# A change to a kernel

A Trainium2 kernel in raw Bass. Each change is traced through the code before it is run; then its result is given, and at the end why.

## The inputs

The reference program's inputs, by name, type and shape:

~~~text
x: float32 [16, 128, 256]
ctx_1024: float32 [16, 128, 256]
mask_BxS2_bf0: bool [16, 128]
L0_attn_ln1_g: float32 [256]
L0_attn_ln1_b: float32 [256]
L0_attn_w_qkv: float32 [256, 768]
L0_attn_b_qkv: float32 [768]
L0_attn_w_out: float32 [256, 256]
L0_attn_b_out: float32 [256]
L0_attn_ln2_g: float32 [256]
L0_attn_ln2_b: float32 [256]
L0_attn_w1: float32 [256, 1024]
L0_attn_b1: float32 [1024]
L0_attn_w2: float32 [1024, 256]
L0_attn_b2: float32 [256]
L0_xattn_Wq: float32 [256, 256]
L0_xattn_bq: float32 [256]
L0_xattn_Wk: float32 [256, 256]
L0_xattn_bk: float32 [256]
L0_xattn_Wv: float32 [256, 256]
L0_xattn_bv: float32 [256]
L0_xattn_Wo: float32 [256, 256]
L0_xattn_bo: float32 [256]
L0_ffn_norm1_w: float32 [256]
L0_ffn_norm2_w: float32 [256]
L0_ffn_wq: float32 [256, 256]
L0_ffn_wk: float32 [256, 256]
L0_ffn_wv: float32 [256, 256]
L0_ffn_wo: float32 [256, 256]
L0_ffn_router_w: float32 [256, 8]
L0_ffn_sh_gate: float32 [256, 512]
L0_ffn_sh_up: float32 [256, 512]
L0_ffn_sh_down: float32 [512, 256]
L0_ffn_e_gate: float32 [8, 256, 512]
L0_ffn_e_up: float32 [8, 256, 512]
L0_ffn_e_down: float32 [8, 512, 256]
L1_attn_WQ: float32 [16, 16, 256]
L1_attn_WK: float32 [16, 16, 256]
L1_attn_WV: float32 [16, 16, 256]
L1_attn_WO: float32 [256, 256]
L1_attn_gamma: float32 [256]
L1_attn_beta: float32 [256]
L1_xattn_Wq: float32 [256, 256]
L1_xattn_bq: float32 [256]
L1_xattn_Wk: float32 [256, 256]
L1_xattn_bk: float32 [256]
L1_xattn_Wv: float32 [256, 256]
L1_xattn_bv: float32 [256]
L1_xattn_Wo: float32 [256, 256]
L1_xattn_bo: float32 [256]
L1_ffn_gate_w: float32 [16, 256]
L1_ffn_gate_b: float32 [16]
L1_ffn_We1: float32 [16, 256, 128]
L1_ffn_be1: float32 [16, 128]
L1_ffn_We2: float32 [16, 128, 256]
L1_ffn_be2: float32 [16, 256]
L1_ffn_We3: float32 [16, 256, 128]
L1_ffn_be3: float32 [16, 128]
L1_ffn_ws1: float32 [256, 256]
L1_ffn_bs1: float32 [256]
L1_ffn_ws2: float32 [256, 256]
L1_ffn_bs2: float32 [256]
L1_ffn_ws3: float32 [256, 256]
L1_ffn_bs3: float32 [256]
~~~

## The kernel

This version passes the check below. Parts that the changes do not touch are left out, as marked.

~~~python
import numpy as np
import concourse.bass as bass
from concourse import mybir
from contextlib import ExitStack
P = 128
D = 256
KC = D // P
NT = 16
H = 16
HD = D // H
HB = 4
NG = H // HB
# ... lines 13 to 22 left out
BRANCH = (ATT0, ATT1)
OUT_BIAS = (ATT0, XATT0, XATT1)
MLP, MOE0, MOE1 = range(3)
F_EXPERTS = {MLP: 2, MOE0: 1, MOE1: 2}
F_CHUNKS = {MLP: 4, MOE0: 4, MOE1: 1}
F_ROUTED = {MLP: 0, MOE0: 8, MOE1: 16}
F_TILES = {MOE0: (2 * NT * P + 8 * (P - 1)) // P, MOE1: (2 * NT * P + 16 * (P - 1)) // P}
# ... lines 30 to 35 stand in the diff
GN = GT * P
VEC = ["ln1_g", "ln1_b", "bq0", "bk0", "ln2_g", "ln2_b", "xbq", "xbk", "n1_w", "n2_w", "gamma",
       "beta", "ybq", "ybk"]
ROW = ["bv0", "bo0", "b2", "xbv", "xbo", "ybv", "ybo"]
C_ID, C_CAUSAL, C_BAND, C_HEAD, C_IOTA, C_CLAMP, C_ZKEYS = 0, 128, 256, 384, 392, 408, 409
# ... lines 41 to 43 left out
def f_cols(f):
    c, gates = F_CHUNKS[f], 1 if f == MLP else 2
    return gates * KC * c * P + c * D + (c * gates if f != MOE0 else 0)
def constants():
# ... lines 48 to 67 left out
    for m, sc in ((0, scale), (1, scale), (2, 1 / scale), (3, 1 / scale)):
        rot[:, 0, 0, m] = (np.cos(ang) * sc).T[pair]
        rot[:, 0, 1, m] = (np.sin(ang) * sc).T[pair] * sign[:, None]
# ... lines 71 to 73 left out
    rot[:, 1, 1, :] = (np.sin(ang).T[pair] * sign[:, None])[:, None]
    g = (1.0 - 2.0 ** (-5.0 - np.arange(H))).astype(np.float32)
    diff = i[None, :] - i[:, None]
    dec = np.exp(np.maximum(diff, 0)[:, None, :].astype(np.float32) * np.log(g)[None, :, None])
# ... lines 78 to 85 stand in the diff
    def back(self, d):
        if isinstance(self.t, int) and self.t < d:
            return Tile(self.l - 1, self.t - d + NT, (self.p + d) % 2) if self.l else None
        return Tile(self.l, self.t - d, (self.p + d) % 2)
# ... lines 90 to 100 left out
def reached(name, tile, k=None):
    per = increments(name, tile.l)
    base = sum(increments(name, l) * NT for l in range(tile.l))
    return tile.t * per + (base + (per if k is None else k))
def build(nc, A):
    f32, f32r, bf16, u32, u8 = mybir.dt.float32, mybir.dt.float32r, mybir.dt.bfloat16, mybir.dt.uint32, mybir.dt.uint8
    i32 = mybir.dt.int32
    ALU, ACT, AX = mybir.AluOpType, mybir.ActivationFunctionType, mybir.AxisListType
    ctx = ExitStack()
    with ctx:
        def sb(name, shape, dt=f32):
            return ctx.enter_context(nc.sbuf_tensor(name, shape, dt))
        x_all = sb("x_all", [P, NT, D])
# ... lines 114 to 138 left out
        def in_turn(*tensors):
            with ExitStack() as scope:
                return [scope.enter_context(nc.sbuf_tensor(name, shape, dt)) for name, shape, dt in tensors]
# ... lines 142 to 157 left out
        act_sb = sb("act_sb", [P, 2, GN])
        pr = sb("pr", [P, NT, 16])
        sc = sb("sc", [P, NT, 16])
# ... lines 161 to 164 left out
        w12 = sb("w12", [P, NT, 4])
        hot = sb("hot", [P, NT, 16])
# ... lines 167 to 198 left out
        with ExitStack() as dense:
            def at_dense(name, shape, dt):
                return dense.enter_context(nc.sbuf_tensor(name, shape, dt))
            fT_lo = at_dense("fT_lo", [P, NT, KC, P], f32r)
            w_raw = at_dense("w_raw", [P, BUFS * f_cols(MOE1)], f32)
# ... lines 204 to 215 stand in the diff
        lg = scratch[:, D + NT * 24:2 * D + NT * 24].rearrange("p (t e) -> p t e", t=NT)
        y_sb = w_odd[:, 0:BUFS * D].rearrange("p (b d) -> p b d", b=BUFS)
        rowT = hT
        w_of = (w_even, w_odd)
        probs = probs_all[:].rearrange("p (g h k) -> p g h k", g=NG, h=HB)
        probsT = probsT_all[:].rearrange("p (g h k) -> p g h k", g=NG, h=HB)
        ps = ctx.enter_context(nc.psum_tensor("ps", [P, 8, 512], f32))
        B_O, B_T, B_QK, B_V = 4, 5, 6, 7
        ident = const[:, C_ID:C_ID + P]
# ... lines 225 to 230 left out
        S = {}
        def sem(name):
            if name not in S:
                S[name] = ctx.enter_context(nc.semaphore(name))
            return S[name]
        for name in ("var1 rstd1 u_norm var2 rstd2 v_norm base_sb uT_out hT_sb qk_out v_out qk_sb swapped km_sb va_sb "
# ... lines 237 to 243 stand in the diff
            if tile is not None:
                eng.wait_ge(S[name], reached(name, tile, k))
        def wait_apart(eng, *waits):
            for name, n in waits:
                eng.wait_ge(S[name], n)
            eng.sem_inc(S["passed"], 1)
        def n_reached(name, f, t, k=None):
            per = {"dve_n": 1}.get(name, 1)
            layers = {"lg_out": (MOE0, MOE1), "lg_sb": (MOE0, MOE1)}.get(name, (MLP, MOE0, MOE1))
            return t * per + NT * per * sum(1 for g in layers if g < f) + (per if k is None else k)
        def pipeline(eng, layers, step):
            first, end = NT * layers[0], NT * (layers[-1] + 1)
# ... lines 256 to 279 left out
        def experts(eng, f, body):
            n, first = F_EXPERTS[f], 2 if f == MOE1 else 1
# ... lines 282 to 290 left out
            for e in range(first + 2 * pairs_, n):
                body(e, e % 2)
        def tiles_before(f, k=0):
            return sum(F_TILES[g] for g in ROUTED if g < f) + k
        def uses_before(f, j, b):
# ... lines 296 to 304 stand in the diff
        def before(f):
            return sum(F_EXPERTS[g] for g in range(f))
        def buffer(f, p):
            return (before(f) + p) % 2
        def high(b, at, n):
            return w_hi[:, b * f_cols(MLP) + at:b * f_cols(MLP) + at + n]
# ... lines 311 to 314 left out
        def units(name, f, e, g, k):
            def per(fl):
                c = F_CHUNKS[fl]
                return {"gate_out": c, "up_out": 0 if fl == MLP else c, "act_done": c, "h_done": 0 if fl == MLP else c,
                        "hi_done": c, "hid_done": c,
                        "down_out": GT, "acc_done": GT}[name]
            base = sum(per(fl) * F_EXPERTS[fl] * GROUPS for fl in range(f))
            return e * (per(f) * GROUPS) + (base + per(f) * g + k)
# ... lines 323 to 333 left out
        def _(sp):
            def load_attention(l):
                sp.dma_start(w_of[l % 2][:], A["w_att"][l]).then_inc(S["w_att%d" % l], 16)
            xv = A["x"].rearrange("s t d -> t s d")
            sp.dma_start(x_all[:, 0:GT, :], xv[:, 0:GT, :]).then_inc(S["x_in0"], 16)
            sp.dma_start(const[:, 0:C_ROT], A["const"][:, 0:C_ROT]).then_inc(S["const_in"], 16)
            sp.dma_start(vecs[:], A["vecs"].rearrange("p (v c) -> p v c", c=KC)).then_inc(S["const_in"], 16)
            load_attention(ATT0)
            sp.dma_start(rows[:], A["rows"].rearrange("a (r d) -> a r d", d=D).to_broadcast([P, len(ROW), D])).then_inc(S["rows_in"], 16)
            for g in range(1, GROUPS):
                sp.dma_start(x_all[:, g * GT:(g + 1) * GT, :], xv[:, g * GT:(g + 1) * GT, :]).then_inc(S["x_in%d" % g], 16)
            sp.dma_start(const[:, C_ROT:C_COLS], A["const"][:, C_ROT:C_COLS]).then_inc(S["late_in"], 16)
            sp.dma_start(router[:], A["router"].rearrange("p (c e) -> p c e", c=KC)).then_inc(S["late_in"], 16)
            sp.dma_start(gate_b[:], A["gate_b"].to_broadcast([P, 16])).then_inc(S["late_in"], 16)
            sp.dma_start(bs2[:], A["be2"][0:1].to_broadcast([P, D])).then_inc(S["late_in"], 16)
            sp.dma_start(pad_u8[:], A["pad"].rearrange("(a s) k -> a s k", a=1).to_broadcast([P, NT, P])).then_inc(S["late_in"], 16)
# ... lines 350 to 373 stand in the diff
            def load_results(f):
                for b in range(BUFS):
                    sp.wait_ge(S["y_out%d" % b], 16 * rounds(f, F_TILES[f], b))
                back = back_dram[f].rearrange("(k t p) d -> p k t d", k=2, p=P)
                for g in range(GROUPS):
                    if g >= 2:
                        sp.wait_ge(S["combined"], (g - 1) * GT)
                    for k in range(2):
                        sp.dma_start(y_back[:, g % 2, k], back[:, k, g * GT:(g + 1) * GT]).then_inc(S["back_in%d" % (g % 2)], 16)
            def store_rows(f):
                to = rows_dram[f].rearrange("(t p) d -> p t d", p=P)
                for g in range(GROUPS):
                    sp.wait_ge(S["n_norm"], n_reached("n_norm", f, (g + 1) * GT - 1))
                    sp.dma_start(to[:, g * GT:(g + 1) * GT], row_of[:, g * GT:(g + 1) * GT]).then_inc(S["rows_out"], 16)
            def load_experts(f):
                def load(e, p):
                    if isinstance(e, int) and e == 0:
                        wait(sp, "x_done", tiles_of(LAST[f], NT - 1))
                    else:
                        sp.wait_ge(S["w_lo_sb"], weights_reached(f, e - 1))
                    src = A["w_f%d" % f]
                    src = src[e] if isinstance(e, int) else src[bass.ds(e, 1)].rearrange("a p n -> (a p) n")
                    sp.dma_start(w_raw[:, 0:f_cols(f)], src).then_inc(S["w_raw_in"], 16)
# ... lines 397 to 402 stand in the diff
                def step(at):
                    if 2 in at and at[2].l in CROSS:
                        wait(sp, "v_out", at[2].back(2))
                        src = A["ctxT"][at[2].t] if isinstance(at[2].t, int) else \
                            A["ctxT"][bass.ds(at[2].t, 1)].rearrange("a p n -> (a p) n")
                        sp.dma_start(ctxT[:, at[2].p].rearrange("p c k -> p (c k)"), src).then_inc(S["ctx_in%d" % at[2].p], 16)
                pipeline(sp, layers, step)
# ... lines 410 to 426 left out
        def _(pool):
# ... lines 428 to 436 left out
            def tables():
                nc.gpsimd.iota(iota_u[:], [[1, P]], base=0, channel_multiplier=0).then_inc(S["tokens_sb"], 1)
                nc.gpsimd.iota(nth_u[:], [[1, 1]], base=1, channel_multiplier=1).then_inc(S["tokens_sb"], 1)
                pool.wait_ge(S["tokens_sb"], 2)
                nc.gpsimd.tensor_copy(iota_all[:], iota_u[:]).then_inc(S["tokens_sb"], 1)
                nc.gpsimd.tensor_copy(nth[:], nth_u[:]).then_inc(S["tokens_sb"], 1)
                nc.gpsimd.memset(chosen[:], 0.0).then_inc(S["tokens_sb"], 1)
                nc.gpsimd.memset(sums[:], 0.0).then_inc(S["tokens_sb"], 1)
                nc.gpsimd.memset(ends[:], 0.0).then_inc(S["tokens_sb"], 1)
                nc.gpsimd.tensor_scalar(steps_of[:], iota, float(P), None, ALU.mult).then_inc(S["tokens_sb"], 1)
                nc.gpsimd.tensor_scalar(tri_bf[:], const[:, C_CAUSAL:C_CAUSAL + P], 0.0, None, ALU.is_lt).then_inc(S["tokens_sb"], 1)
                pool.wait_ge(S["tokens_sb"], 9)
            def fetch(f, j):
                b = j % BUFS
                if j >= BUFS:
                    pool.wait_ge(S["row_out"], tiles_before(f, j - BUFS + 1))
                nc.gpsimd.indirect_dma_start(row_in[:, b], None, rows_dram[f],
                                             bass.IndirectOffsetOnAxis(ap=from_u[:, j:j + 1], axis=0)).then_inc(S["row_in%d" % b], 16)
            def send_back(f, j):
                b = j % BUFS
# ... lines 457 to 462 stand in the diff
                n = F_TILES[f]
                for j in range(BUFS):
                    fetch(f, j)
                for j in range(n):
                    if j + BUFS < n:
                        fetch(f, j + BUFS)
                    if f == MOE0:
                        send_back(f, j)
            def fetch_results():
                for b in range(BUFS):
                    pool.wait_ge(S["y_put%d" % b], 16 * rounds(MOE1, F_TILES[MOE1], b))
                for t in range(NT):
                    if t >= 2 * GT:
                        pool.wait_ge(S["combined"], NT + t - 2 * GT + 1)
                    for k in range(2):
                        nc.gpsimd.indirect_dma_start(y_back[:, t // GT % 2, k, t % GT], None, back_dram[MOE1],
                                                     bass.IndirectOffsetOnAxis(ap=slot_u[:, k, t:t + 1], axis=0)
                                                     ).then_inc(S["got%d" % (t % (2 * GT))], 16)
# ... lines 481 to 489 left out
            def cosines(tile):
                if tile.l in ROTARY:
                    wait(pool, "qk_sb", tile)
                    nc.gpsimd.tensor_tensor(qk_cos[:], qk[:, tile.p], rotation(tile.l)[:, 0], ALU.mult).then_inc(S["pool_m"], 1)
            def keys(tile):
# ... lines 495 to 501 left out
                if tile.l == XATT0:
                    two = tile.back(2)
# ... lines 504 to 508 left out
            def base(tile):
# ... lines 510 to 515 left out
                dst = r_all if tile.l in BRANCH else x_all
# ... lines 517 to 539 left out
            def norm_stage(f):
                def step(at):
                    if 2 in at:
                        t, p = at[2]
                        wait_apart(pool, ("n_var", n_reached("n_var", f, t)))
                        per, eps = (1.0 / D, 1e-6) if f == MOE0 else (1.0, 1e-5)
# ... lines 546 to 556 left out
            def split_weights(f):
                def body(e, p):
# ... lines 559 to 561 left out
                    pool.wait_ge(S["w_hi_sb"], weights_reached(f, e + 1))
                    nc.gpsimd.tensor_tensor(low(b, 0, n), w_raw[:, 0:n], high(b, 0, n).bitcast(f32),
                                            ALU.subtract).then_inc(S["w_lo_sb"], 1)
# ... lines 565 to 569 left out
            pool.wait_ge(S["late_in"], 80)
            pool.wait_ge(S["acc_done"], units("acc_done", MLP, F_EXPERTS[MLP] - 1, GROUPS - 1, GT))
            pipeline(pool, (XATT0, ATT1), step)
            norm_stage(MOE0)
            split_weights(MOE0)
            move_rows(MOE0)
# ... lines 576 to 581 stand in the diff
        def _(pe):
            mm, tr = nc.tensor.matmul, nc.tensor.transpose
            def scores(tile, groups):
                p, last = tile.p, tile.back(1)
# ... lines 586 to 741 left out
            def feed_forward(f):
                n = F_CHUNKS[f]
                def three(out, parts, first, last):
                    for k, (a, b) in enumerate(parts):
                        ins = mm(out, a, b, start=first and k == 0, stop=last and k == 2)
                    return ins
                def up(e, p, g):
# ... lines 749 to 777 left out
                def body(e, p):
                    for g in range(GROUPS):
# ... lines 780 to 784 left out
                        elif not (isinstance(e, int) and e == 0):
                            down(e - 1, 1 - p, GROUPS - 1)
                def origins():
                    n = F_TILES[f]
                    pe.wait_ge(S["row_hot"], 2 * (f - MLP))
                    for bank, table, made in ((0, tile_in, "tile_nth"), (1, slot_tile, "tile_grp")):
                        pe.wait_ge(S[made], f - MLP)
# ... lines 792 to 797 stand in the diff
                    pe.wait_ge(S["scan_done"], f - MLP)
                    out = ps[:, 4, D:2 * D].rearrange("p (t e) -> p t e", e=16)[:, :, 0:n]
                    mm(out, tri_bf[:], chosen[:, FRONT:, 0:n], start=True, stop=False)
                    mm(out, ones_bf[:], sums[:, 1, FRONT - 1:FRONT - 1 + NT, 0:n], start=False, stop=True)
                    mm(ps[:, 5, D:D + n], ones_bf[:], sums[:, 1, FRONT + NT - 1, 0:n], start=True, stop=True).then_inc(S["rank_out"], 1)
                    pe.wait_ge(S["rank_sb"], 2 * (f - MLP))
# ... lines 804 to 806 left out
                experts(pe, f, body)
                n_e = F_EXPERTS[f] - 1
                if f == MOE0:
                    pe.wait_ge(S["hid_done"], units("hid_done", f, n_e, GROUPS - 1, n))
                    origins()
# ... lines 812 to 817 stand in the diff
                pe.wait_ge(S["row_in%d" % at.b], at.round * 16 + 16 * (uses_before(f, 0, at.b) + 1))
                if not at.early:
                    pe.wait_ge(S["rowT_sb"], at.j + tiles_before(f, -1))
                for c in range(KC):
# ... lines 822 to 830 stand in the diff
                        pe.wait_ge(S[free], at.j + tiles_before(f, -1))
                    for fc in range(n):
                        for c in range(KC):
                            col = (which * KC + c) * n * P + fc * P
                            last = mm(ps[:, 2 * which + at.two, fc * P:(fc + 1) * P], w[:, col:col + P], rowT[:, at.two, c, :],
                                      start=c == 0, stop=c == KC - 1)
# ... lines 837 to 843 stand in the diff
                for fc in range(n):
                    last = mm(ps[:, 4 + at.two, 0:D], h_in[:, at.two, fc * P:(fc + 1) * P],
                              w[:, first + fc * D:first + (fc + 1) * D], start=fc == 0, stop=fc == n - 1)
                last.then_inc(S["t_down"], 1)
            def tiles(f):
                n, lag = F_TILES[f], LAG[f]
# ... lines 850 to 870 stand in the diff
            pipeline(pe, (ATT0,), step)
            norm_stage(MLP)
            feed_forward(MLP)
            pe.wait_ge(S["late_in"], 80)
# ... lines 875 to 883 left out
        def _(act):
            def copy(dst, src, scale=None, bias=None):
                if scale is None and bias is None:
                    return nc.scalar.activation(dst, src, ACT.Copy)
                return nc.scalar.activation(dst, src, ACT.Identity, scale=1.0 if scale is None else scale,
                                            bias=0.0 if bias is None else bias)
# ... lines 890 to 970 left out
            def norm_stage(f):
                def step(at):
                    if 0 in at:
# ... lines 974 to 987 left out
                        copy(fT_hi[:, at_tile(t)], hT[:, p:p + 1]).then_inc(S["fT_hi_sb"], 1)
                norm_pipeline(act, step, lambda: high_weights(f, 0, 0, 0, 1))
            def gate(f, step_):
                if step_ == 0:
                    E = F_ROUTED[f]
                    act.wait_ge(S["gate_p"], NT + (1 if f == MOE0 else 3))
                    nc.scalar.activation(sc[:, :, 0:E], pr[:, :, 0:E], ACT.Exp).then_inc(S["act_gate"], 1)
                if step_ == 4 and f == MOE0:
                    act.wait_ge(S["gate_p"], NT + 2)
                    nc.scalar.activation(w12[:, :, 1:2], w12[:, :, 0:1], ACT.Exp).then_inc(S["act_gate"], 1)
                if step_ == 13 and f == MOE0:
                    nth_of_slots(f)
            def nth_of_slots(f):
                act.wait_ge(S["tile_hot"], f - MLP)
                n = F_TILES[f]
                copy(tile_in[:, :, 0:n], slot_tile[:, :, 0:n], nth[:]).then_inc(S["tile_nth"], 1)
            def store_result(f, j):
# ... lines 1005 to 1010 stand in the diff
                    act.wait_ge(S["w_raw_in"], e * 16 + 16 * (before(f) + 1))
                    if not isinstance(e, int) or e >= 2:
                        act.wait_ge(S["down_out"], units("down_out", f, e - 2, GROUPS - 1, GT))
                    if f != MOE0:
                        k = F_CHUNKS[f] * (1 if f == MLP else 2)
                        copy(f_bias[:, b, 0:k], w_raw[:, n - k:n]).then_inc(S["f_bias_sb"], 1)
                step_ = n // pieces
                last = copy(high(b, piece * step_, step_), w_raw[:, piece * step_:(piece + 1) * step_])
                if piece == pieces - 1:
                    last.then_inc(S["w_hi_sb"], 1)
            def feed_forward(f):
                n = F_CHUNKS[f]
                def body(e, p):
                    last_expert = isinstance(e, int) and e == F_EXPERTS[f] - 1
                    for g in range(GROUPS):
                        for fc in range(n):
# ... lines 1027 to 1029 left out
                            bias = f_bias[:, buffer(f, p), fc:fc + 1]
# ... lines 1031 to 1034 left out
                            if f == MLP:
                                nc.scalar.activation(h_tmp[:, q % 2, :], src, ACT.Gelu, bias=bias).then_inc(S["act_done"], 1)
                                act.wait_ge(S["act_done"], units("act_done", f, e, g, fc + 1))
                            else:
                                nc.scalar.activation(act_sb[:, q % 2, :], src, ACT.Silu,
                                                     bias=bias if f == MOE1 else 0.0).then_inc(S["act_done"], 1)
                                act.wait_ge(S["h_done"], units("h_done", f, e, g, fc + 1))
# ... lines 1042 to 1044 left out
                            copy(hid_hi[:, g % 2, fc], h_tmp[:, q % 2, :]).then_inc(S["hi_done"], 1)
                            if f != MLP and e == 0:
                                gate(f, q)
                        if g in (1, 2) and not last_expert:
                            high_weights(f, e + 1, 1 - p, g - 1, 2)
                if f != MOE0:
# ... lines 1051 to 1056 stand in the diff
                act.wait_ge(S["row_out"], tiles_before(f, j + 1))
                if j >= 2:
                    act.wait_ge(S["t_up"], tiles_before(f, j - 1))
                if f == MOE1:
                    last = copy(rowT[:, j % 2].rearrange("p c k -> p (c k)"), ps[:, 6 + j % 2, 0:D])
                else:
                    for c in range(KC):
                        last = copy(rowT[:, j % 2, c], ps[:, 6 + j % 2, c * P:(c + 1) * P], vec("n2_w", c))
                last.then_inc(S["rowT_sb"], 1)
            def tile_gate(f, j):
                n = F_CHUNKS[f] * P
# ... lines 1068 to 1074 stand in the diff
                tile_turned(f, 0)
                tile_turned(f, 1)
                tile_gate(f, 0)
                for j in range(1, n):
# ... lines 1079 to 1086 left out
            act.wait_ge(S["const_in"], 32)
# ... lines 1088 to 1099 left out
        def _(dve):
            tt, ts, stt = nc.vector.tensor_tensor, nc.vector.tensor_scalar, nc.vector.scalar_tensor_tensor
# ... lines 1102 to 1120 left out
            def normalise(tile):
                p, two = tile.p, tile.back(2)
# ... lines 1123 to 1169 left out
            def values(tile):
# ... lines 1171 to 1175 left out
                dst = va[:, p, :, 0:HD]
# ... lines 1177 to 1203 left out
                def link(ins, k):
                    ins.then_inc(S["dve_o"], 1)
                    wait(dve, "dve_o", tile, k)
# ... lines 1207 to 1230 left out
            def residual(tile):
                dst = (r_tile if tile.l in BRANCH else x_tile)(tile.t)
# ... lines 1233 to 1283 left out
            def norm_stage(f):
                def step(at):
                    src = x_tile if f == MOE1 else r_tile
                    if 0 in at:
# ... lines 1288 to 1291 left out
                        dst = v[:, p] if f == MLP else row_of[:, t, 0:D] if isinstance(t, int) else \
                            row_of[:, at_tile(t), 0:D].rearrange("p a d -> p (a d)")
                        if f == MOE0:
                            ins = ts(dst, src(t), rstd[:, p, 0:1], None, ALU.mult)
                        else:
                            ins = ts(dst, src(t), mv[:, p, 0:1], rstd[:, p, 0:1], ALU.subtract, ALU.mult)
                        ins.then_inc(S["n_norm"], 1)
                        if f != MOE1:
                            tt(x_tile(t), x_tile(t), src(t), ALU.add).then_inc(S["gate_p" if f == MLP else "n_base"], 1)
# ... lines 1301 to 1324 left out
            def link(ins):
                ins.then_inc(S["gate"], 1)
                chain[0] += 1
                dve.wait_ge(S["gate"], chain[0])
# ... lines 1329 to 1357 left out
            def place(f, first, second):
# ... lines 1359 to 1362 left out
                for i in range(4):
                    dst = sums[:, i % 2]
                    ins = tt(padded(dst, 0), padded(src, 0), padded(src, 1 << i), ALU.add)
# ... lines 1366 to 1369 left out
            def hot_rows(k):
                tt(slot_row[:, k * NT:(k + 1) * NT], iota_all[:].unsqueeze(1).to_broadcast([P, NT, P]),
                   part[:, 1, k * NT:(k + 1) * NT].unsqueeze(2).to_broadcast([P, NT, P]), ALU.is_equal).then_inc(S["row_hot"], 1)
            def slots(f, step_):
# ... lines 1374 to 1376 left out
                if step_ == 0:
                    dve.wait_ge(S["rank_out"], f - MLP)
                    nc.vector.tensor_copy(act_rank, ps[:, 4, D:2 * D]).then_inc(S["rank_sb"], 1)
                    nc.vector.tensor_copy(n_all[:, 0:n], ps[:, 5, D:D + n]).then_inc(S["rank_sb"], 1)
# ... lines 1381 to 1385 left out
                    for i in range(3 if f == MOE0 else 4):
                        src, dst = ends[:, i % 2], ends[:, 1 - i % 2]
                        link(tt(dst[:, FRONT:FRONT + n], src[:, FRONT:FRONT + n], src[:, FRONT - (1 << i):FRONT - (1 << i) + n], ALU.add))
                last = ends[:, 1 if f == MOE0 else 0]
                if step_ == 1:
# ... lines 1391 to 1397 left out
                    ts(part_u[:, 0], flat, 7, None, ALU.logical_shift_right).then_inc(S["slots_sb"], 1)
                    ts(part_u[:, 1], flat, P - 1, None, ALU.bitwise_and).then_inc(S["slots_sb"], 1)
                    dve.wait_ge(S["slots_sb"], 2 * (f - MLP))
                    nc.vector.tensor_copy(part[:], part_u[:]).then_inc(S["part_sb"], 1)
                if step_ == 2:
                    past = scratch[0:1, 0:m * n].rearrange("p (m e) -> p m e", e=n)
                    link(tt(past, last[0:1, FRONT:FRONT + n].unsqueeze(1).to_broadcast([1, m, n]),
                            iota_all[0:1, 0:m].unsqueeze(2).to_broadcast([1, m, n]), ALU.is_le))
                    link(nc.vector.tensor_reduce(expert_f[0:1, 0:m], past, AX.X, ALU.add))
                    ts(expert_of[0:1, r, 0:m], expert_f[0:1, 0:m], float(n - 1), None, ALU.min).then_inc(S["experts_sb"], 1)
                if step_ == 3:
                    dve.wait_ge(S["part_sb"], f - MLP)
                    table = slot_tile[:, :, 0:m]
                    tt(table, iota_all[:, 0:m].unsqueeze(1).to_broadcast([P, 2 * NT, m]),
                       part[:, 0].unsqueeze(2).to_broadcast([P, 2 * NT, m]), ALU.is_equal).then_inc(S["tile_hot"], 1)
                    hot_rows(0)
                if step_ == 4:
                    table = slot_tile[:, :, 0:m]
                    dve.wait_ge(S["tile_nth"], f - MLP)
                    tt(table, table, iota_all[:, 0:2 * NT].unsqueeze(2).to_broadcast([P, 2 * NT, m]),
                       ALU.mult).then_inc(S["tile_grp"], 1)
                    hot_rows(1)
                if step_ == 5:
                    dve.wait_ge(S["hot_out"], f - MLP)
                    nth_, grp_ = ps[:, 0, 0:m], ps[:, 1, 0:m]
                    a, b, c = (scratch[:, i * P:i * P + m] for i in range(3))
                    nth_ps, nth_ = nth_, scratch[:, 3 * P:3 * P + m]
                    link(nc.vector.tensor_copy(nth_, nth_ps))
                    link(ts(a, grp_, float(NT), -float(NT), ALU.is_ge, ALU.mult))
                    link(tt(a, a, grp_, ALU.add))
                    link(stt(out=b, in0=a, scalar=float(P), in1=nth_, op0=ALU.mult, op1=ALU.add))
                    ts(from_u[:, 0:m], b, -1.0, 0.0, ALU.add, ALU.max).then_inc(S["from_done" if f == MOE1 else "from_sb"], 1)
                    if f == MOE0:
                        link(ts(c, nth_, 0.0, NOWHERE, ALU.is_equal, ALU.mult))
                        link(stt(out=a, in0=grp_, scalar=float(P), in1=nth_, op0=ALU.mult, op1=ALU.add))
                        dve.wait_ge(S["from_sb"], 1)
                        stt(out=to_u[:, 0:m], in0=a, scalar=-1.0, in1=c, op0=ALU.add, op1=ALU.add).then_inc(S["from_done"], 1)
# ... lines 1435 to 1458 left out
            def gate_moe1(step_):
# ... lines 1460 to 1473 left out
                if step_ == 3:
# ... lines 1475 to 1479 left out
                    link(tt(sc[:].rearrange("p t (g e) -> p t g e", g=4), sc[:].rearrange("p t (g e) -> p t g e", g=4), k4, ALU.add))
                    best(sc, 0)
                if step_ == 4:
                    best(sc, 1)
                    one_hot(hot[:], 0, 16)
                    one_hot(sc[:], 1, 16)
                    place(MOE1, hot[:], sc[:])
# ... lines 1487 to 1493 stand in the diff
                    for fc in range(n):
                        q = g * n + fc
                        h = h_tmp[:, q % 2, :]
                        if f != MLP:
                            dve.wait_ge(S["up_out"], units("up_out", f, e, g, fc + 1))
                            dve.wait_ge(S["act_done"], units("act_done", f, e, g, fc + 1))
                            if f == MOE0:
                                ins = tt(h, ps[:, 2 + q % 2, :], act_sb[:, q % 2, :], ALU.mult)
                            else:
                                ins = stt(out=h, in0=ps[:, 2 + q % 2, :], scalar=f_bias[:, buffer(f, p), 1:2],
                                          in1=act_sb[:, q % 2, :], op0=ALU.add, op1=ALU.mult)
                            ins.then_inc(S["h_done"], 1)
                        dve.wait_ge(S["hi_done"], units("hi_done", f, e, g, fc + 1))
                        tt(hid_lo[:, g % 2, fc], h, hid_hi[:, g % 2, fc].bitcast(f32), ALU.subtract).then_inc(S["hid_done"], 1)
# ... lines 1508 to 1520 left out
                def body(e, p):
# ... lines 1522 to 1535 left out
                dve.wait_ge(S["acc_done"], units("acc_done", f, n_e, GROUPS - 1, GT))
            def tile_hidden(f, j):
                b, n = j % BUFS, F_CHUNKS[f] * P
                dve.wait_ge(S["t_up"], tiles_before(f, j + 1))
                dve.wait_ge(S["t_act"], tiles_before(f, j + 1))
                if j >= 2:
                    dve.wait_ge(S["t_down"], tiles_before(f, j - 1))
                up, dst = ps[:, 2 + j % 2, 0:n], h_in[:, j % 2, 0:n]
# ... lines 1544 to 1550 stand in the diff
                b = j % BUFS
                dve.wait_ge(S["t_down"], tiles_before(f, j + 1))
# ... lines 1553 to 1563 stand in the diff
                    if j < n:
# ... lines 1565 to 1570 stand in the diff
                        dve.wait_ge(S["got%d" % (t % (2 * GT))], 32 * (t // (2 * GT) + 1))
                    elif t % GT == 0:
                        dve.wait_ge(S["back_in%d" % (g % 2)], 32 * (g // 2 + 1))
                    x = x_all[:, t]
                    link(stt(out=x, in0=y_back[:, g % 2, 0, t % GT], scalar=w12[:, t, 3:4], in1=x, op0=ALU.mult, op1=ALU.add))
                    stt(out=x, in0=y_back[:, g % 2, 1, t % GT], scalar=w12[:, t, 2:3], in1=x, op0=ALU.mult,
                        op1=ALU.add).then_inc(S["combined"], 1)
                dve.wait_ge(S["combined"], NT * (f - MLP))
            dve.wait_ge(S["const_in"], 32)
            dve.wait_ge(S["setup"], 7)
# ... lines 1581 to 1583 left out
            dve.wait_ge(S["late_in"], 80)
# ... lines 1585 to 1594 left out
def kernel(**inputs):
# ... lines 1596 to 1622 left out
    be2 = np.concatenate([a[n + "bs2"][None], np.zeros((1, D), np.float32), a[n + "be2"]])
# ... lines 1624 to 1637 left out
    A = {k[3:]: nc.dram_tensor(k, v.shape, mybir.dt.from_np(v.dtype), kind="ExternalInput").ap() for k, v in arrays.items()}
    A["out"] = nc.dram_tensor("out_0", (NT, P, D), mybir.dt.float32, kind="ExternalOutput").ap()
# ... lines 1640 to 1642 left out
~~~

## The check

Each version is built for the chip and then run in the instruction-level simulator with its race detector on. The run must end, and the outputs must be finite and agree with the reference within bounds. A version can fail by a data race, a semaphore race, a deadlock, NaN or inf, wrong values, a read of memory that it has not written, or a refusal by the build. The simulator fills memory that was never written with NaN and refuses most reads of bytes that still belong to an earlier tile.

## Change 1, to the kernel above

~~~diff
--- before.py
+++ after.py
@@ -30,6 +30,7 @@
 ROUTED = (MOE0, MOE1)
 LAG = {MOE0: 1, MOE1: 2}
 BUFS = 4
+W_BUFS = {MOE0: 4, MOE1: 8}
 NOWHERE = 1e6
 FRONT = 8
 GROUPS, GT = 4, 4
@@ -78,8 +79,11 @@
     c[:, C_DECAY:] = (dec * (diff >= 0)[:, None, :]).reshape(P, H * P)
     return c
 class Slots:
-    def __init__(self, i, k):
-        self.j, self.b, self.two, self.round, self.early = i * BUFS + k, k % BUFS, k % 2, i + k // BUFS, isinstance(i, int) and i * BUFS + k < 2
+    def __init__(self, f, i, k):
+        n = W_BUFS[f]
+        self.j, self.two, self.early = i * n + k, k % 2, isinstance(i, int) and i * n + k < 2
+        self.b, self.round = k % BUFS, i * (n // BUFS) + k // BUFS
+        self.w, self.w_round = k % n, i + k // n
 class Tile:
     def __init__(self, l, t, p):
         self.l, self.t, self.p = l, t, p
@@ -204,12 +208,16 @@
             hid_hi = at_dense("hid_hi", [P, 2, 4, GN], f32r)
             hid_lo = at_dense("hid_lo", [P, 2, 4, GN], f32r)
             h_tmp = at_dense("h_tmp", [P, 2, GN], f32)
+        combT, bias_sum = in_turn(("combT", [16, NT, P], f32), ("bias_sum", [P, 4, 2, D], f32))
         y_back = sb("y_back", [P, 2, 2, GT, D])
         w_tile0 = sb("w_tile0", [P, BUFS * f_cols(MOE1)])
         w_tile1 = sb("w_tile1", [P, f_cols(MOE0)])
         sb("gap", [P, BUFS * D])
         w_tile2 = sb("w_tile2", [P, f_cols(MOE0)])
-        bias_in = sb("bias_in", [P, BUFS, D])
+        comb = sb("comb", [P, NT, 16])
+        comb2 = sb("comb2", [P, NT, 16])
+        be2 = sb("be2", [16, D])
+        sb("gap2", [P, D])
         h_in = sb("h_in", [P, 2, GN])
         act_rank = scratch[:, 0:D]
         pairs = scratch[:, D:D + NT * 24].rearrange("p (a e) -> p a e", e=6)
@@ -237,7 +245,7 @@
                      "scores_out p_sub probs pT_out pT_sb ret_sb pv_out zero_exp o_norm oT_out oT_sb y_out x_done "
                      "sum_sb sum_out ctx_in0 ctx_in1 pad_mask pad_in gn_var gn_rstd zmax_sb gn_eps dve_ln dve_sm dve_o pool_r pool_m "
                      "n_sq n_var n_rstd n_norm n_base n_out n_sb fT_hi_sb fT_sb lg_out lg_sb dve_n pool_n "
-                     "x_in0 x_in1 x_in2 x_in3 const_in rows_in late_in tokens_sb rows_out scan scan_done rank_out rank_sb slots_sb experts_sb part_sb row_hot tile_hot tile_nth tile_grp hot_out from_sb from_done row_in0 row_in1 row_in2 row_in3 w_tile_in0 w_tile_in1 w_tile_in2 w_tile_in3 row_out rowT_sb t_gate t_up t_act t_h t_down t_y y_out0 y_out1 y_out2 y_out3 y_put0 y_put1 y_put2 y_put3 back_in0 back_in1 got0 got1 got2 got3 got4 got5 got6 got7 combined  w_att0 w_att1 w_att2 w_att3 w_att4 w_raw_in f_bias_sb w_hi_sb w_lo_sb setup passed gate gate_p "
+                     "x_in0 x_in1 x_in2 x_in3 const_in rows_in late_in tokens_sb rows_out scan scan_done rank_out rank_sb slots_sb experts_sb part_sb row_hot tile_hot tile_nth tile_grp hot_out from_sb from_done row_in0 row_in1 row_in2 row_in3 w_tile_in0 w_tile_in1 w_tile_in2 w_tile_in3 w_tile_in4 w_tile_in5 w_tile_in6 w_tile_in7 be2_in weights_sb comb2_sb comb_sb combT_out combT_sb bias_out bias_sb bias_done row_out rowT_sb t_gate t_up t_act t_h t_down t_y y_out0 y_out1 y_out2 y_out3 y_put0 y_put1 y_put2 y_put3 back_in0 back_in1 got0 got1 got2 got3 got4 got5 got6 got7 combined  w_att0 w_att1 w_att2 w_att3 w_att4 w_raw_in f_bias_sb w_hi_sb w_lo_sb setup passed gate gate_p "
                      "gate_out up_out act_done h_done hi_done hid_done down_out acc_done act_gate stored").split():
             sem(name)
         def wait(eng, name, tile, k=None):
@@ -296,9 +304,12 @@
             return sum(1 for g in ROUTED if g < f for i in range(F_TILES[g]) if i % BUFS == b) + sum(1 for i in range(j) if i % BUFS == b)
         def rounds(f, j, b):
             return uses_before(f, j, b) - uses_before(f, 0, b)
+        def w_uses(f, b):
+            return sum(1 for g in ROUTED if g < f for i in range(F_TILES[g]) if i % W_BUFS[g] == b)
         def w_tile(f, b):
             if f == MOE1:
-                return w_tile0[:, b * f_cols(f):(b + 1) * f_cols(f)]
+                region, at = ((w_tile0, b), (w_tile1, b - 4), (w_tile2, b - 7))[(b >= 4) + (b >= 7)]
+                return region[:, at * f_cols(f):(at + 1) * f_cols(f)]
             return (w_tile0, w_tile1, w_tile2, w_tile3)[b][:, 0:f_cols(f)]
         rows_dram = {f: nc.dram_tensor("rows_of_%d" % f, (NT * P, D), f32, kind="Internal").ap() for f in ROUTED}
         back_dram = {f: nc.dram_tensor("back_of_%d" % f, (2 * NT * P if f == MOE0 else F_TILES[f] * P, D), f32, kind="Internal").ap() for f in ROUTED}
@@ -350,24 +361,16 @@
             load_attention(XATT0)
             def load_tiles(f):
                 def load(j):
-                    b = j % BUFS
-                    if j >= BUFS:
-                        sp.wait_ge(S["t_down"], tiles_before(f, j - BUFS + 1))
-                        if f == MOE1:
-                            sp.wait_ge(S["t_y"], tiles_before(f, j - BUFS + 1))
-                    elif j == 0 or f == MOE1:
+                    n, b = W_BUFS[f], j % W_BUFS[f]
+                    if j >= n:
+                        sp.wait_ge(S["t_down"], tiles_before(f, j - n + 1))
+                    elif j == 0 or f == MOE1 and j < 4:
                         sp.wait_ge(S["w_lo_sb"], weights_reached(f, F_EXPERTS[f] - 1))
                     else:
                         sp.wait_ge(S["acc_done"], units("acc_done", f, F_EXPERTS[f] - 1, GROUPS - 1, GT))
                     e = sp.value_load(expert_of[0:1, ROUTED.index(f), j:j + 1], min_val=0, max_val=F_ROUTED[f] - 1)
-                    first = 1 if f == MOE0 else 2
-                    sp.dma_start(w_tile(f, b), A["w_f%d" % f][bass.ds(e + first, 1)].rearrange("a p n -> (a p) n")
+                    sp.dma_start(w_tile(f, b), A["w_f%d" % f][bass.ds(e + F_EXPERTS[f], 1)].rearrange("a p n -> (a p) n")
                                  ).then_inc(S["w_tile_in%d" % b], 16)
-                    if f == MOE1:
-                        if j == 0:
-                            sp.wait_ge(S["acc_done"], units("acc_done", f, F_EXPERTS[f] - 1, GROUPS - 1, GT))
-                        sp.dma_start(bias_in[:, b], A["be2"][bass.ds(e + first, 1)].to_broadcast([P, D])
-                                     ).then_inc(S["w_tile_in%d" % b], 16)
                 sp.wait_ge(S["experts_sb"], f - MLP)
                 for j in range(F_TILES[f]):
                     load(j)
@@ -397,6 +400,8 @@
                 experts(sp, f, load)
                 if f in ROUTED:
                     store_rows(f)
+                    if f == MOE1:
+                        sp.dma_start(be2[:], A["be2"][2:18]).then_inc(S["be2_in"], 16)
                     return
                 sp.wait_ge(S["acc_done"], units("acc_done", f, F_EXPERTS[f] - 1, GROUPS - 1, GT))
             def load_ctx(layers):
@@ -457,6 +462,18 @@
                 pool.wait_ge(S["t_y"], tiles_before(f, j + 1))
                 nc.gpsimd.indirect_dma_start(back_dram[f], bass.IndirectOffsetOnAxis(ap=to_u[:, j:j + 1], axis=0), y_sb[:, b], None,
                                              bounds_check=2 * NT * P - 1, oob_is_err=False).then_inc(S["y_out%d" % b], 16)
+            def biases():
+                both = lambda w: w.unsqueeze(2).to_broadcast([P, NT, 16])
+                pool.wait_ge(S["weights_sb"], 1)
+                nc.gpsimd.tensor_tensor(comb2[:], sc[:], both(w12[:, :, 2]), ALU.mult).then_inc(S["comb2_sb"], 1)
+                nc.gpsimd.tensor_tensor(comb[:], hot[:], both(w12[:, :, 3]), ALU.mult).then_inc(S["comb2_sb"], 1)
+                pool.wait_ge(S["comb2_sb"], 2)
+                nc.gpsimd.tensor_tensor(comb[:], comb[:], comb2[:], ALU.add).then_inc(S["comb_sb"], 1)
+                pool.wait_ge(S["acc_done"], units("acc_done", MOE1, F_EXPERTS[MOE1] - 1, GROUPS - 1, GT))
+                for q in range(NT // 2):
+                    pool.wait_ge(S["bias_sb"], q + 1)
+                    x = x_all[:, 2 * q:2 * q + 2]
+                    nc.gpsimd.tensor_tensor(x, x, bias_sum[:, q % 4], ALU.add).then_inc(S["bias_done"], 1)
             def move_rows(f):
                 pool.wait_ge(S["rows_out"], 16 * GROUPS * (f - MLP))
                 pool.wait_ge(S["from_done"], f - MLP)
@@ -576,6 +593,7 @@
             pipeline(pool, (RET, XATT1), step)
             norm_stage(MOE1)
             split_weights(MOE1)
+            biases()
             move_rows(MOE1)
             fetch_results()
         @block.tensor
@@ -792,6 +810,21 @@
                         for i in range(2 * NT):
                             last = mm(ps[:, bank, 0:n], slot_row[:, i], table[:, i, 0:n], start=i == 0, stop=i == 2 * NT - 1)
                     last.then_inc(S["hot_out"], 1)
+                def biases():
+                    pe.wait_ge(S["comb_sb"], 1)
+                    pe.wait_ge(S["h_done"], units("h_done", f, F_EXPERTS[f] - 1, GROUPS - 1, n))
+                    for t in range(NT):
+                        last = tr(ps[0:16, t // 4, t % 4 * P:(t % 4 + 1) * P], comb[:, t], ident)
+                    last.then_inc(S["combT_out"], 1)
+                    pe.wait_ge(S["be2_in"], 16)
+                    pe.wait_ge(S["combT_sb"], 4)
+                    for t in range(NT):
+                        if t >= 8 and t % 2 == 0:
+                            pe.wait_ge(S["bias_sb"], t // 2 - 3)
+                        last = mm(ps[:, 4 + t // 2 % 4, t % 2 * D:(t % 2 + 1) * D], combT[:, t], be2[:], start=True, stop=True)
+                        if t % 2:
+                            last.then_inc(S["bias_out"], 1)
+                    pe.wait_ge(S["bias_sb"], NT // 2)
                 def ranks(free):
                     n = F_ROUTED[f]
                     pe.wait_ge(S["acc_done"], free)
@@ -812,6 +845,7 @@
                 down(n_e, n_e % 2, GROUPS - 1)
                 if f == MOE1:
                     ranks(units("acc_done", f, n_e, GROUPS - 1, GT))
+                    biases()
                     origins()
                 pe.wait_ge(S["acc_done"], units("acc_done", f, n_e, GROUPS - 1, GT))
             def tile_turn(f, at):
@@ -822,9 +856,9 @@
                     last = tr(ps[:, 6 + at.two, c * P:(c + 1) * P], row_in[:, at.b, c * P:(c + 1) * P], ident)
                 last.then_inc(S["row_out"], 1)
             def tile_up(f, at):
-                n, per = F_CHUNKS[f], 1 if f == MOE0 else 2
-                w = w_tile(f, at.b)
-                pe.wait_ge(S["w_tile_in%d" % at.b], at.round * (16 * per) + 16 * (uses_before(f, 0, at.b) + per))
+                n = F_CHUNKS[f]
+                w = w_tile(f, at.w)
+                pe.wait_ge(S["w_tile_in%d" % at.w], at.w_round * 16 + 16 * (w_uses(f, at.w) + 1))
                 pe.wait_ge(S["rowT_sb"], at.j + tiles_before(f, 1))
                 for which, name, free in ((0, "t_gate", "t_act"), (1, "t_up", "t_h")):
                     if not at.early:
@@ -837,7 +871,7 @@
                     last.then_inc(S[name], 1)
             def tile_down(f, at):
                 n = F_CHUNKS[f]
-                w, first = w_tile(f, at.b), 2 * KC * n * P
+                w, first = w_tile(f, at.w), 2 * KC * n * P
                 pe.wait_ge(S["t_h"], at.j + tiles_before(f, 1))
                 if not at.early:
                     pe.wait_ge(S["t_y"], at.j + tiles_before(f, -1))
@@ -850,21 +884,22 @@
                 def step(i, k):
                     whole = not isinstance(i, int)
                     if whole or k + 1 < n:
-                        tile_turn(f, Slots(i, k + 1))
+                        tile_turn(f, Slots(f, i, k + 1))
                     if whole or k < n:
-                        tile_up(f, Slots(i, k))
+                        tile_up(f, Slots(f, i, k))
                     if whole or k >= lag:
-                        tile_down(f, Slots(i, k - lag))
-                tile_turn(f, Slots(0, 0))
-                tile_turn(f, Slots(0, 1))
-                tile_up(f, Slots(0, 0))
-                for k in range(1, BUFS):
+                        tile_down(f, Slots(f, i, k - lag))
+                tile_turn(f, Slots(f, 0, 0))
+                tile_turn(f, Slots(f, 0, 1))
+                tile_up(f, Slots(f, 0, 0))
+                body = W_BUFS[f]
+                for k in range(1, body):
                     step(0, k)
-                rounds_ = (n - BUFS) // BUFS
+                rounds_ = (n - body) // body
                 with pe.Fori(0, rounds_) as i:
-                    for k in range(BUFS, 2 * BUFS):
+                    for k in range(body, 2 * body):
                         step(i, k)
-                for k in range((rounds_ + 1) * BUFS, n + lag):
+                for k in range((rounds_ + 1) * body, n + lag):
                     step(0, k)
             pe.wait_ge(S["const_in"], 32)
             pe.wait_ge(S["setup"], 7)
@@ -1005,6 +1040,15 @@
                 b = j % BUFS
                 act.wait_ge(S["t_y"], tiles_before(f, j + 1))
                 act.dma_start(back_dram[f][j * P:(j + 1) * P], y_sb[:, b]).then_inc(S["y_put%d" % b], 16)
+            def biases():
+                act.wait_ge(S["combT_out"], 1)
+                for q in range(4):
+                    copy(combT[:, 4 * q:4 * q + 4].rearrange("p t k -> p (t k)"), ps[0:16, q, :]).then_inc(S["combT_sb"], 1)
+                for q in range(NT // 2):
+                    act.wait_ge(S["bias_out"], q + 1)
+                    if q >= 4:
+                        act.wait_ge(S["bias_done"], q - 3)
+                    copy(bias_sum[:, q % 4].rearrange("p t d -> p (t d)"), ps[:, 4 + q % 4, :]).then_inc(S["bias_sb"], 1)
             def high_weights(f, e, p, piece, pieces):
                 b, n = buffer(f, p), f_cols(f)
                 if piece == 0:
@@ -1051,6 +1095,7 @@
                     act.wait_ge(S["f_bias_sb"], 1 if f == MLP else F_EXPERTS[MLP] + 1)
                 experts(act, f, body)
                 if f == MOE1:
+                    biases()
                     nth_of_slots(f)
                 act.wait_ge(S["acc_done"], units("acc_done", f, F_EXPERTS[f] - 1, GROUPS - 1, GT))
             def tile_turned(f, j):
@@ -1068,7 +1113,7 @@
                 act.wait_ge(S["t_gate"], tiles_before(f, j + 1))
                 if j >= 2:
                     act.wait_ge(S["t_h"], tiles_before(f, j - 1))
-                bias = w_tile(f, j % BUFS)[:, f_cols(f) - 2:f_cols(f) - 1] if f == MOE1 else 0.0
+                bias = w_tile(f, j % W_BUFS[f])[:, f_cols(f) - 2:f_cols(f) - 1] if f == MOE1 else 0.0
                 nc.scalar.activation(act_sb[:, j % 2, 0:n], ps[:, j % 2, 0:n], ACT.Silu, bias=bias).then_inc(S["t_act"], 1)
             def tiles(f):
                 n = F_TILES[f]
@@ -1487,7 +1532,11 @@
                 if step_ == 5:
                     for k, h in ((0, hot), (1, sc)):
                         link(tt(lg, h[:], pr[:], ALU.mult))
-                        link(nc.vector.tensor_reduce(w12[:, :, 3 - k], lg, AX.X, ALU.add))
+                        ins = nc.vector.tensor_reduce(w12[:, :, 3 - k], lg, AX.X, ALU.add)
+                        if k == 0:
+                            link(ins)
+                    ins.then_inc(S["weights_sb"], 1)
+                    dve.wait_ge(S["weights_sb"], 1)
             def feed_forward(f):
                 n = F_CHUNKS[f]
                 def hidden(e, p, g):
@@ -1544,7 +1593,7 @@
                 if f == MOE0:
                     ins = tt(dst, up, act_sb[:, j % 2, 0:n], ALU.mult)
                 else:
-                    ins = stt(out=dst, in0=up, scalar=w_tile(f, b)[:, f_cols(f) - 1:f_cols(f)], in1=act_sb[:, j % 2, 0:n],
+                    ins = stt(out=dst, in0=up, scalar=w_tile(f, j % W_BUFS[f])[:, f_cols(f) - 1:f_cols(f)], in1=act_sb[:, j % 2, 0:n],
                               op0=ALU.add, op1=ALU.mult)
                 ins.then_inc(S["t_h"], 1)
             def tile_result(f, j):
@@ -1553,11 +1602,7 @@
                 if rounds(f, j, b):
                     dve.wait_ge(S[("y_out%d" if f == MOE0 else "y_put%d") % b], 16 * rounds(f, j, b))
                 y = ps[:, 4 + j % 2, 0:D]
-                if f == MOE0:
-                    ins = nc.vector.tensor_copy(y_sb[:, b], y)
-                else:
-                    ins = tt(y_sb[:, b], y, bias_in[:, b], ALU.add)
-                ins.then_inc(S["t_y"], 1)
+                nc.vector.tensor_copy(y_sb[:, b], y).then_inc(S["t_y"], 1)
             def tiles(f):
                 n = F_TILES[f]
                 for j in range(n + LAG[f]):
@@ -1565,6 +1610,8 @@
                         tile_hidden(f, j)
                     if j >= LAG[f]:
                         tile_result(f, j - LAG[f])
+                if f == MOE1:
+                    dve.wait_ge(S["bias_done"], NT // 2)
                 for t in range(NT):
                     g = t // GT
                     if f == MOE1:
~~~

### Trace

1. Hunks in order.
- `W_BUFS = {MOE0: 4, MOE1: 8}`: depth of the weight ring.
- `Slots(f, i, k)`: gains `w`, `w_round`; `b`, `round` recomputed.
- SBUF: `combT`, `bias_sum` through `in_turn`; `bias_in` becomes `comb`, `comb2`, `be2`, `gap2`.
- 13 new semaphores.
- `w_uses`; `w_tile` spreads MOE1 over `w_tile0/1/2`.
- `load_tiles`: ring depth, the `t_y` wait and the `bias_in` DMA go.
- SP: `be2` DMA after `store_rows(MOE1)`.
- Pool `biases`: `comb2`, `comb`, `x_all`.
- PE `biases`: banks 0-3, then 4-7; called between `ranks` and `origins`.
- PE tiles: loop body of `W_BUFS[f]`.
- ACT `biases`; `tile_gate` index.
- DVE: `weights_sb`, scalar index, plain copy in `tile_result`, `bias_done` wait.

2. Layout, in bytes from `fT_lo`. Dense: `fT_lo` 0-16384, `w_raw` 3080 columns 16384-28704, `hid_hi` 28704-45088, `hid_lo` 45088-61472, `h_tmp` to 65568. Afterwards: `y_back` 0-16384, `w_tile0` to 28704, `w_tile1` (3072 columns) to 40992, `gap` to 45088, `w_tile2` to 57376, then 4 x 1024 for `comb`, `comb2`, `be2`, `gap2`, up to 61472. The removed `bias_in` was 4096, so `h_in` stays put. `combT` (8192) and `bias_sum` (8192) lie exactly over `fT_lo` and `y_back`. No growth.

3. Does `comb` hit live `hid_lo`? `comb` is at offset 12288 of `hid_lo`, which is `[1, 2]`; `be2` is at 14336, `[1, 3]`. MOE1 has one chunk and writes only `hid_lo[:, g % 2, 0]`, offsets 0-2047 and 8192-10239. The last users of chunks 2 and 3 belong to MOE0, before MOE1's norm. SP issues `be2` after waiting for `n_norm` of MOE1. Closed.

4. Do the eight MOE1 tiles fit? `f_cols(MOE1)` = 512 + 256 + 2 = 770. Three tiles in `w_tile1` take 2310 of 3072, one in `w_tile2` takes 770. Slots 4-6 go to `w_tile1`, 7 to `w_tile2`. These lie over `hid_hi` and `hid_lo`; j = 4..7 takes the `else` branch and waits for the last `acc_done`, so every down product is finished. j = 0..3 lie over `w_raw` and wait for the last `w_lo_sb`. MOE0 takes the same branches as before.

5. Ring reuse. Load j = 8 waits for `t_down` of tile 0. Bias columns 768 and 769 are read by ACT and DVE; PE issues the down product only after `t_h`, and DVE gives `t_h` after `t_act`. So `t_down` covers both readers. The old `t_y` wait guarded `bias_in`, which is gone. One DMA per slot is in flight, because `t_down` of the old tile follows PE's wait for its load.

6. Counts. F_TILES are 39 and 47. MOE0 leaves 10, 10, 10, 9 loads on `w_tile_in0..3` and 0 on 4..7, which is what `w_uses` returns. First MOE1 wait on slot 0: 16 * 11 = 176; on slot 4: 16. PE loop for MOE1: `rounds_` = 39 // 8 = 4, covering j = 8..39, then k = 40..48. Middle trip i = 2, k = 9: j = 25, b = 1, round = 4 + 2 = 6 = 25 // 4, w = 1, w_round = 3 = 25 // 8. Lagged k = 8 - 2 = 6: j = 8i + 6, w = 6, w_round = i. Last tile k = 46: w = 6, w_round = 5, round 11. MOE0 keeps 8 rounds and its tail from 36. All agree.

7. Weights and `comb`. DVE's `w12[:, :, 3]` comes from `hot` and is linked; `w12[:, :, 2]` comes from `sc` and increments `weights_sb`. Pool forms `hot*w12[3]` and `sc*w12[2]`, waits for `comb2_sb` 2, adds. The broadcast [P, NT, 16] matches. The pairing agrees with the combine's `w12[:, t, 3:4]` and `2:3`. Could DVE overwrite `hot` or `sc` while Pool reads them? The printed parts of `slots` do not write either; some lines are left out, so nothing more can be said.

8. PE transposes. `ps[0:16, t // 4, ...]` uses banks 0-3. PE waits for the last `h_done`, and DVE gave that after `act_done`, so ACT and DVE are out of these banks. ACT copies banks 0-3 and PE waits for `combT_sb` 4 before `origins` reuses banks 0 and 1. ACT's write of `combT` over `fT_lo` follows `combT_out`; matmuls complete in program order by the Trainium skill's TensorE page, so all `fT_lo` reads are over.

9. PE bias products. K = 16, `combT[:, t]` [16, 128], `be2` [16, 256], output [128, 256] in one bank, both operands fp32 at partition 0. Rows 2:18 of `A["be2"]` are the 16 routed biases after `bs2` and a zero row. Two products share a bank, both with `start=True`: the Trainium skill's PSUM page says this clears bits, not data, and neither half accumulates later. Banks 4-7 are free: `ranks` waited for the final `acc_done` and for `rank_sb`. t = 8 waits for `bias_sb` 1, t = 14 for 4. After it PE waits for 8, which frees banks 4-7 for the tiles.

10. Staging. ACT q = 4 waits for `bias_done` 1 before overwriting `bias_sum[:, 0]`; q = 7 waits for 4. Pool adds two x tiles at a time, after the final `acc_done`. DVE's combine waits for `bias_done` 8 before touching `x_all`. No two adders overlap.

11. Cycle? PE needs `comb_sb` (Pool, from DVE's `weights_sb`), then `combT_sb` (ACT), then `bias_sb`, which needs Pool's `bias_done`, which needs `acc_done`, already met in `ranks`. ACT reaches `nth_of_slots` afterwards, and DVE waits there for `tile_nth`; nothing in `biases` needs DVE past the gate steps and `acc_done`. The placement of gate step 5 is in left-out lines, but step 4 feeds the `scan` that `ranks` needs. No cycle is visible.

12. Reuse of `bias_sum` by `y_back`. `fetch_results` writes group 1 of `y_back` (8192-16384) for t = 4..7 by Pool-issued DMAs. The last readers are Pool's adds q = 4..7, giving `bias_done` 5..8. Does anything order them? Pool waits for `y_put`, never for `bias_done`; ACT waited only up to 4, and DVE's wait for 8 comes after its last `t_y`. Only Pool's own queue order stands between. The Trainium skill says Q7 cores do not form a barrier between consecutive Pool instructions, so this is not a completion signal. In time, 47 tiles lie between the add and this DMA, each fetched by later Pool instructions, so the bytes cannot plausibly be lost. Whether the detector accepts a read followed by a later DMA from the same in-order queue is not settled by the code. This stays open as a possible data race.

13. Ranking. Capacity, counts, banks, values and waits close. The riskiest new access is the `y_back` DMA over `bias_sum` from step 12, ordered by Pool's queue and the long `y_put` chain alone; next is the unseen part of `slots` beside Pool's read of `hot` and `sc`. Neither is a certain failure. The forecast is a pass, with a data race as the main alternative.

Verdict before the run: it passes the check (chance of passing: 66 in 100).

### Result

The version failed with a data race.

~~~text
RaceCondition: Single-core race (core 0)
WRITE(y_back) without proper synchronization with prior op READ(bias_sum) which is Pool instruction #685, but this WRITE is only synchronized with Pool instructions through #684. The current op is SDMA packets on SWDGE queue 0 (qPoolDynamic) engines 0,1,2,3,4,5,6,7,8,9,10,11,12,13,14,15 (#133 on engine 0).
Prior Instruction I-2981 :  PL TensorTensor wait:S[bias_sb]>=5 out=[dt.float32@x_all_set+2048:[[4096, 128], [1, 512]]] in=[dt.float32@x_all_set+2048:[[4096, 128], [1, 512]], dt.float32@bias_sum_set:[[2048, 128], [1, 512]]] op=AluOpType.add  update:S[bias_done]++1
Current Instruction I-3204 :  PL DMACopy out=[dt.float32@y_back_set+2048:[[4096, 128], [1, 256]]] in=[dt.float32@back_of_2_set:[[256, 6016], [1, 256]], dt.uint32@slot_u_set+4:[[32, 128], [1, 1]], R[Pool_last_index_3202]] queue=qPoolDynamic mode=Copy oob_is_err=True cce_op=AluOpType.bypass single_packet=False ant_dge_precooked=False  update:S[got4]+=16
~~~

## Trying a fix

Step 12 found this: Pool #685, waiting for `bias_sb` 5, is the q = 4 add reading `bias_sum[:, 0]`; the `got4` gather overwrites it. ACT's `bias_done` waits end at 4, hence #684. `fetch_results` must wait for all eight adds; placed there, row fetches need not.

~~~diff
--- before.py
+++ after.py
@@ -487,4 +487,5 @@
                         send_back(f, j)
             def fetch_results():
+                pool.wait_ge(S["bias_done"], NT // 2)
                 for b in range(BUFS):
                     pool.wait_ge(S["y_put%d" % b], 16 * rounds(MOE1, F_TILES[MOE1], b))
~~~

The eight adds raise `bias_done` to exactly 8, and all stand before `fetch_results` in Pool's order, so the wait orders every `bias_sum` read before the gathers and cannot close a cycle. `combT` is already covered through `bias_out` and `bias_sb`. No space or count changes. The race appeared at the first gather of group 1, so the later gathers, the combine and the output values are still untested; that is the remaining risk. Chance of passing: 90 in 100.

The patched version passed the check.

The pass confirms that the missing `bias_done` wait was the fault; the patched version was not run on a chip. The patch cures it: all eight adds complete before any gather of `fetch_results`. It keeps the whole change. Ahead of the `y_put` loop, the wait also holds the gathers for t = 0..3, which lie over `combT`, not `bias_sum`; a wait at t = `GT` would order only what needs it.

## Why change 1 failed

The deciding rule is the one the race message applies: program order on Pool does not order an add's read before a later DMA write; a wait on the add's completion does. Before the change these bytes last held `fT_lo`, read by PE's matmuls, and the `y_put` chain through `t_y` and `t_down` covered those. No such chain carries Pool's last four adds.

On a chip the Trainium skill says completion gates only waiters and consecutive Pool instructions are no barrier between Q7 cores, so the order is unguaranteed. The 47 tiles in between make loss improbable. Harm is not run and stays unclear.

The trace in hindsight. Step 12 had the fault, then let "the bytes cannot plausibly be lost" put elapsed time in place of an order, and called the detector's view of the queue unsettled. Step 13 forecast a pass over an open race.

The printed code pointed to the answer. `move_rows` comes between the adds and the gathers, yet it contains no wait for `bias_done`. `biases` itself puts `pool.wait_ge(S["comb2_sb"], 2)` between two Pool instructions and their Pool consumer, and `tables` does the same with `tokens_sb`. These show that Pool's own order was not relied on. What step 12 cites about the Q7 cores points the same way. Step 12 should have closed as a race to be expected in the check.

The tile counts, ring waits and layout sums of steps 2 to 6 recount correctly, and no second fault showed once the patched version ran.

To carry over. When a new buffer lies over one that a later DMA writes, trace the DMA's waits to the highest completion count they prove for each reader. If a staging ring's reuse waits stop short of the last compute read, neither the issuing engine's queue order nor elapsed time fills the gap.
